# A change to a kernel

A Trainium2 kernel in raw Bass. Each change is traced through the code before it is run; then its result is given, and at the end why.

## The inputs

From the reference program:

~~~python
kernel_name = 'mk_perceiver_d2_seqx_r8_c82c2b'
~~~

The reference program's inputs, by name, type and shape:

~~~text
x: float32 [128, 32, 128]
ctx_768: float32 [128, 257, 96]
L0_xattn_Wq: float32 [128, 1024]
L0_xattn_Wk: float32 [96, 1024]
L0_xattn_Wv: float32 [96, 1024]
L0_xattn_Wo: float32 [1024, 128]
L0_xattn_bo: float32 [128]
L0_attn_Wq: float32 [128, 16, 64]
L0_attn_Wk: float32 [128, 16, 64]
L0_attn_Wv: float32 [128, 16, 64]
L0_attn_Wo: float32 [16, 64, 128]
L0_attn_proj: float32 [64, 64]
L0_attn_W1: float32 [128, 512]
L0_attn_b1: float32 [512]
L0_attn_W2: float32 [512, 128]
L0_attn_b2: float32 [128]
L0_attn_ln1_g: float32 [128]
L0_attn_ln1_b: float32 [128]
L0_attn_ln2_g: float32 [128]
L0_attn_ln2_b: float32 [128]
L0_ffn_gate_w: float32 [8, 128]
L0_ffn_w1: float32 [8, 128, 128]
L0_ffn_b1: float32 [8, 128]
L0_ffn_w2: float32 [8, 128, 128]
L0_ffn_b2: float32 [8, 128]
L0_ffn_w3: float32 [8, 128, 128]
L0_ffn_b3: float32 [8, 128]
L0_ffn_sw1: float32 [256, 128]
L0_ffn_sw2: float32 [256, 128]
L0_ffn_sw3: float32 [128, 256]
L1_xattn_q_w: float32 [128, 128]
L1_xattn_q_b: float32 [128]
L1_xattn_kv_w: float32 [96, 256]
L1_xattn_kv_b: float32 [256]
L1_xattn_proj_w: float32 [128, 128]
L1_xattn_proj_b: float32 [128]
L1_attn_Wq: float32 [128, 128]
L1_attn_Wk: float32 [128, 128]
L1_attn_Wv: float32 [128, 128]
L1_attn_Wo: float32 [128, 128]
L1_attn_bo: float32 [128]
L1_ffn_gate_w: float32 [32, 128]
L1_ffn_expert_gate: float32 [32, 64, 128]
L1_ffn_expert_up: float32 [32, 64, 128]
L1_ffn_expert_down: float32 [32, 128, 64]
L1_ffn_shared_gate_w: float32 [64, 128]
L1_ffn_shared_up_w: float32 [64, 128]
L1_ffn_shared_down_w: float32 [128, 64]
~~~

## The kernel

This version passes the check below. Parts that the changes do not touch are left out, as marked.

~~~python
from contextlib import ExitStack
import numpy as np
import concourse.bass as bass
from concourse import mybir
F32 = mybir.dt.float32
F32R = mybir.dt.float32r
ACT = mybir.ActivationFunctionType
ALU = mybir.AluOpType
AX = mybir.AxisListType
B, N, D = 128, 32, 128
P = 128
T = B * N // P
SEQ = P // N
C, CA = 96, 97
NK = 257
H = 16
# ... lines 17 to 24 left out
E0, E1 = 8, 32
# ... lines 26 to 31 left out
        sb = lambda n, s: ctx.enter_context(nc.sbuf_tensor(n, s, F32))
# ... lines 33 to 41 left out
        self.ps = ctx.enter_context(nc.psum_tensor("ps", [P, 8, 512], F32))
    def sem(self, name):
        self.sems.append(self.nc.alloc_semaphore(name))
        return self.sems[-1]
# ... lines 46 to 78 left out
def stage_xattn(nc, k, w, ctx_q, ctx_k, ctx_l, last_mask, scratch, next_loads, x_dram, ident):
    name = "l0"
    with ExitStack() as ctx:
        sb = lambda n, s: ctx.enter_context(nc.sbuf_tensor(f"{name}_{n}", s, F32))
        sem = lambda n: k.sem(f"{name}_{n}")
        ps = k.ps
# ... lines 85 to 114 left out
        S_B, W_B = 0, 4
        Q_B, Y_B, X_B = S_B, W_B, W_B + 1
# ... lines 117 to 126 left out
        counted, next_in, lp_ok, lp_set, lt_ok = sem("counted"), sem("next_in"), sem("lp_ok"), sem("lp_set"), sem("lt_ok")
# ... lines 128 to 332 left out
        def _(dve):
            def turned(t):
                dve.wait_ge(xt_mm, t + 1)
                nc.vector.tensor_copy(xnT[:, :], ps[:, X_B, 0:P]).then_inc(xt_sb, 1)
# ... lines 337 to 429 left out
        def _(act):
            def exps(u, par, again=True):
                if again:
                    act.wait_ge(lp_ok, u - 1)
                for hg in range(HG):
                    if hg % 2 == 0:
                        act.wait_ge(nm_ok, 2 * u + hg // 2 + 1)
                    nc.scalar.activation(probs[:, par % 2, hg, :], ps[:, S_B + hg, 0:NK], ACT.Exp,
                                         bias=nmax[:, par, hg:hg + 1], accum_out=den[:, par, hg:hg + 1]
# ... lines 439 to 492 left out
        def _(pool):
            def normal(u, b, j, again):
# ... lines 495 to 497 left out
                nc.gpsimd.tensor_tensor(pn[:, b % 2, :, :], probs[:, b % 2, :, 0:NK - 1],
                                        rden[:, b, :, None].to_broadcast([P, HG, NK - 1]), ALU.mult).then_inc(norm_ok, 1)
                nc.gpsimd.tensor_tensor(last_p[:, j, HG * b:HG * b + HG], probs[:, b % 2, :, NK - 1], rden[:, b, :],
                                        ALU.mult).then_inc(lp_ok, 1)
            def spread_last(t, j):
                pool.wait_ge(lt_ok, t + 1)
                nc.gpsimd.tensor_tensor(last_bd[:, j, :, :], last_pT[:, None, :].to_broadcast([P, SEQ, N]),
                                        last_m[:, :, None].to_broadcast([P, SEQ, N]), ALU.mult).then_inc(last_ok, 1)
# ... lines 506 to 515 left out
def heads_weights(nc, ctx, w, ctx_t, ctx_l, last_mask):
    sizes = {"ka": [CA, D], "va": [CA, D], "wq": [P, D], "wo": [P, D], "hm4": [P, HG], "head_mask": [P, H], "qb": [P, 1]}
    sb = lambda n, size: ctx.enter_context(nc.sbuf_tensor(f"l1_{n}", size, F32))
    bufs = {n: sb(n, size) for n, size in sizes.items()}
# ... lines 520 to 525 stand in the diff
    with ExitStack() as ctx:
        sb = lambda n, s: ctx.enter_context(nc.sbuf_tensor(f"{name}_{n}", s, F32))
        sem = lambda n: k.sem(f"{name}_{n}")
        ps = k.ps
        scale = DH1 ** -0.5
        ka, va, wq, wo, hm4, hm, qb, ctxl, last_m, ctxT = [bufs[n] for n in (
            "ka", "va", "wq", "wo", "hm4", "head_mask", "qb", "ctxl", "last_m", "ctxT")]
# ... lines 533 to 550 left out
        S_B, T_B, KV_B, O_B = 0, 4, 6, 7
# ... lines 552 to 558 left out
        cleared, lp_set, w_out, lw_in, next_in = sem("cleared"), sem("lp_set"), sem("w_out"), sem("lw_in"), sem("next_in")
# ... lines 560 to 570 left out
        def _(sp):
# ... lines 572 to 588 left out
            for dst, src in next_loads:
                sp.dma_start(dst[:], src).then_inc(next_in, 16)
# ... lines 591 to 594 left out
            sp.wait_ge(next_in, 16 * len(next_loads))
# ... lines 596 to 779 left out
        def _(act):
# ... lines 781 to 790 left out
            def exps(v, b, half):
                act.wait_ge(nm_ok, 2 * v + half + 1)
                for hg in (2 * half, 2 * half + 1):
                    nc.scalar.activation(probs[:, b, hg, :], ps[:, S_B + hg, 0:NK], ACT.Exp,
                                         bias=nmax[:, b, hg:hg + 1], accum_out=den[:, b, hg:hg + 1]
# ... lines 796 to 838 left out
        def _(pool):
            def last_keys(t, j):
                nc.gpsimd.tensor_copy(kv[:, j, :, K_W:NK], klast[:, bass.ds(SEQ * t, SEQ)][:, :, None]).then_inc(kl_ok, 1)
            def spread(t, j):
                pool.wait_ge(q_sb, t + 1)
                shape = [P, SEQ, HG, N]
                nc.gpsimd.tensor_tensor(qbd[:, j, :, :, :],
                                        qT[:, :].rearrange("p (b n) -> p b n", b=SEQ)[:, :, None, :].to_broadcast(shape),
                                        hm4[:, None, :, None].to_broadcast(shape), ALU.mult).then_inc(qbd_ok, 1)
# ... lines 848 to 874 left out
def performer_weights(nc, ctx, w):
# ... lines 876 to 879 left out
    bufs = {n: ctx.enter_context(nc.sbuf_tensor(f"enc_{n}", size, F32)) for n, size in sizes.items()}
    return bufs, [(bufs[n], w[n]) for n in sizes]
def stage_performer(nc, k, bufs, kept):
    dn = float(DH0) ** -0.25
    with ExitStack() as ctx:
        sb = lambda n, s: ctx.enter_context(nc.sbuf_tensor(f"enc_{n}", s, F32))
        ps = k.ps
# ... lines 887 to 889 left out
        w1, w2, b1, rows = [bufs[n] for n in ("w1", "w2", "b1", "rows")]
        with ExitStack() as att:
            sb = lambda n, s: att.enter_context(nc.sbuf_tensor(f"enc_{n}", s, F32))
            sbr = lambda n, s: att.enter_context(nc.sbuf_tensor(f"enc_{n}", s, F32R))
# ... lines 894 to 896 left out
            xs = sbr("xs", [P, T, 2, P])
            shift = sb("shift", [P, T])
            W_Q, W_DQ, W_K, W_DK, W_V = range(5)
            NG = T // 4
# ... lines 901 to 917 left out
            ones, allmax = sb("ones", [1, P]), sb("allmax", [1, 1])
# ... lines 919 to 921 left out
            NH = len(held)
            stored, back = [sem(f"stored{n}") for n in range(NH)], [sem(f"back{n}") for n in range(2)]
# ... lines 924 to 928 left out
            X_B, PAIRS = 6, (0, 4, 2)
# ... lines 930 to 935 left out
            heads = lambda ap: ap.rearrange("p (h d) -> p h d", h=H)
# ... lines 937 to 1088 left out
            def _(act):
# ... lines 1090 to 1125 left out
                def normal(g):
                    if g > 1:
                        act.wait_ge(xt_mm, g - 1)
                    for n in (2, 3):
                        t = 4 * g + n
                        last = nc.scalar.activation(xn4[:, g % 2, n, :], k.x[:, t, :], ACT.Identity,
                                                    bias=shift[:, t:t + 1], scale=k.rstd[:, t:t + 1])
# ... lines 1133 to 1278 left out
        with ExitStack() as net:
            sb = lambda n, s: net.enter_context(nc.sbuf_tensor(f"net_{n}", s, F32))
            sem = lambda n: k.sem(f"net_{n}")
            PART = 4
            NG = T // PART
            w1g, cols = sb("w1g", [P, FF]), bufs["cols"]
            up_bias, down_bias, b1p = sb("up_bias", [P, NF]), sb("down_bias", [P, NF]), sb("b1p", [P, NF])
            ones = sb("ones", [P, P])
            row = sb("row", [P, D])
            n4, nT = sb("n4", [P, 2, PART, D]), sb("nT", [P, 2, PART * P])
            low, m = sb("low", [P, 2, 512]), sb("m", [P, 2, 512])
            hT = sb("hT", [P, 2, NF, 512])
            f4, neg_half, part = sb("f4", [P, 2, PART, D]), sb("neg_half", [P, PART]), sb("part", [P, 5, PART])
# ... lines 1292 to 1296 left out
            T_B, U_B, Y_B = 0, 2, 6
# ... lines 1298 to 1303 left out
            def _(pe):
# ... lines 1305 to 1309 left out
                def up(g, j, c, reused):
                    if reused:
                        pe.wait_ge(h_ok, NF * g + c - NF + 1)
                    nc.tensor.matmul(ps[:, U_B + c, :], w1g[:, c * P:c * P + P], nT[:, j, :], start=True,
                                     stop=True).then_inc(up_mm, 1)
                def down(g, j, n):
                    if n == 0:
                        pe.wait_ge(h_ok, NF * g + NF)
                    for c in range(NF):
                        last = nc.tensor.matmul(ps[:, Y_B + j, n * P:n * P + D], hT[:, j, c, n * P:n * P + P],
                                                w2[:, c, :], start=c == 0, stop=c == NF - 1)
                    if n == PART - 1:
                        last.then_inc(y_mm, 1)
# ... lines 1323 to 1354 left out
            def _(dve):
                nc.vector.memset(ones[:, :], 1.0).then_inc(set_ok, 1)
# ... lines 1357 to 1380 left out
                def variances(g):
# ... lines 1382 to 1388 left out
                    nc.vector.tensor_tensor(part[:, 2, :], col(2), col(5), ALU.add).then_inc(p_ok, 1)
# ... lines 1390 to 1433 left out
            def _(act):
# ... lines 1435 to 1444 left out
                def turned(g, j):
                    act.wait_ge(tr_mm, g + 1)
                    nc.scalar.copy(nT[:, j, :], ps[:, T_B + j, :]).then_inc(tr_ok, 1)
# ... lines 1448 to 1453 left out
                def expo(g, c, reused):
# ... lines 1455 to 1457 left out
                    nc.scalar.activation(m[:, c % 2, :], low[:, c % 2, :], ACT.Exp, scale=-1.0).then_inc(m_ok, 1)
# ... lines 1459 to 1477 left out
            def _(pool):
                wide = [P, PART, D]
                def base(g, j):
                    pool.wait_ge(n_ok, PART * g + PART)
                    r, xs = part_of(res, g), part_of(k.x, g)
# ... lines 1483 to 1486 left out
                    nc.gpsimd.tensor_tensor(r, r, row[:, None, :].to_broadcast(wide), ALU.add).then_inc(base_ok, 1)
                    nc.gpsimd.tensor_tensor(xs, xs, rows[:, 4:5, :].to_broadcast(wide), ALU.add).then_inc(xb_ok, 1)
# ... lines 1489 to 1501 left out
                def added(g, j):
                    pool.wait_ge(fa_ok, g + 1)
                    n, xs = f4[:, j, :, :], part_of(k.x, g)
                    nc.gpsimd.tensor_tensor(n, n, rows[:, 3:4, :].to_broadcast(wide), ALU.mult).then_inc(g_ok, 1)
                    pool.wait_ge(g_ok, g + 1)
                    pool.wait_ge(xb_ok, g + 1)
                    nc.gpsimd.tensor_tensor(xs, n, xs, ALU.add).then_inc(x_ok, 1)
# ... lines 1509 to 1515 left out
def ranked_mask(nc, dve, count, s, gt, eq, lower, mask, n, keep, base):
# ... lines 1517 to 1521 left out
    nc.vector.tensor_tensor(eq, eq, lower[:, None, :, :].to_broadcast(shape), ALU.mult).then_inc(count, 1)
# ... lines 1523 to 1529 left out
def router_logits(nc, k, ctx, name, gate, gate_in, n_experts, logits, sb, sem):
    xn, xnT = sb("xn_r", [P, 2, D]), sb("xnT_r", [P, 2, P])
    xn_ok, xt_mm, xt_sb, lg_mm = sem("xn_ok_r"), sem("xt_mm_r"), sem("xt_sb_r"), sem("lg_mm")
    ps = k.ps
# ... lines 1534 to 1549 left out
    def scalar(act):
        with act.Fori(0, T // 2) as i:
            for j in range(2):
                act.wait_ge(xt_mm, 2 * i + j + 3)
# ... lines 1554 to 1560 stand in the diff
    with ExitStack() as ctx:
        sb = lambda n, s: ctx.enter_context(nc.sbuf_tensor(f"m0_{n}", s, F32))
        sbr = lambda n, s: ctx.enter_context(nc.sbuf_tensor(f"m0_{n}", s, F32R))
        sem = lambda n: k.sem(f"m0_{n}")
        ps = k.ps
        gate, lower = sb("gate", [P, E0]), sb("lower", [P, E0, E0])
        w1, w2, w3 = sb("w1", [P, ED]), sb("w2", [P, ED]), sb("w3", [P, ED])
        bcols = sb("bcols", [P, 3, E0])
        sw12, sw3 = sb("sw12", [P, 4 * P]), sb("sw3", [P, 2, D])
        wide = sbr("wide", [P, 4, ED])
        xn4, xf = sb("xn4", [P, 2, 4, D]), sb("xf", [P, T, P])
# ... lines 1572 to 1594 stand in the diff
        four = lambda b: ps[:, b, :].rearrange("p (t q) -> p t q", t=4)
        shared_no = lambda v: 2 * (v // UNITS) + SHARED.index(v % UNITS)
        is_shared = lambda v: v % UNITS in SHARED
        expert_no = lambda v: E0 * (v // UNITS) + v % UNITS - sum(s < v % UNITS for s in SHARED)
        unit_of = lambda n: [v for v in range(UNITS) if not is_shared(v)][n % E0] + UNITS * (n // E0)
        block = ctx.enter_context(nc.Block())
        @block.sync
        def _(sp):
            sp.dma_start(gate[:, :], w["gate"]).then_inc(g_in, 16)
            sp.dma_start(lower[:, :, :], w["lower"]).then_inc(g_in, 16)
            for dst, src in loads:
# ... lines 1606 to 1624 stand in the diff
            def route(g):
                pe.wait_ge(xf_ok, g + 1)
                for n in range(4):
                    t = 4 * g + n
                    last = nc.tensor.matmul(ps[:, L_B if g else FIRST_B, t * E0:t * E0 + E0], xf[:, t, :], gate[:, :],
                                            start=True, stop=True)
                last.then_inc(lg_mm, 1)
            def turn_gains(g, bank):
# ... lines 1633 to 1638 stand in the diff
                for n in range(4):
                    last = nc.tensor.transpose(ps[0:2 * E0, bank, n * P:n * P + P], comb[:, g % 2, n, :], k.ident[:, :])
                last.then_inc(ct_mm, 1)
            def up(v):
                g, b = v // UNITS, v % 2
                if v > 1:
                    pe.wait_ge(act_ok, v - 1)
                    if is_shared(v - 2):
                        pe.wait_ge(sh_ok, shared_no(v - 2) + 1)
                    else:
                        pe.wait_ge(g3_ok, expert_no(v - 2) + 1)
                if is_shared(v):
                    c = SHARED.index(v % UNITS)
                    pe.wait_ge(xl_ok, g + 1)
                    pe.nop(nofuse=True)
                    for half, done in ((0, g_mm), (1, u_mm)):
                        at_c = (2 * half + c) * P
                        product(nc, ps[:, 2 * half + b, :], [sw_wide[:, m, at_c:at_c + P] for m in range(2)],
                                [xg[:, g % 2, m, :] for m in range(2)]).then_inc(done, 1)
                else:
                    n = expert_no(v)
                    e = n % E0
                    pe.wait_ge(lo_ok, n + 1)
# ... lines 1662 to 1668 stand in the diff
                    c = SHARED.index(v % UNITS)
                    pe.wait_ge(sh_ok, shared_no(v) + 1)
                    if c == 0:
                        pe.wait_ge(ct_ok, min(g + 2, NG))
                        if g > 1:
# ... lines 1674 to 1680 stand in the diff
                    n = expert_no(v)
                    e = n % E0
# ... lines 1683 to 1695 stand in the diff
                for n in range(4):
                    last = nc.tensor.matmul(ps[:, ACC + g % 2, n * P:n * P + D], acc[:, g % 2, n * P:n * P + P], k.ident[:, :],
                                            start=False, stop=n == 3)
                last.then_inc(at_mm, 1)
            def consts():
                pe.wait_ge(ba_ok, 1)
                for e in range(E0):
                    last = nc.tensor.matmul(ps[:, ACC + 1, e * E0:e * E0 + E0], w2[:, e * D:e * D + D], b1_act[:, :],
                                            start=True, stop=True)
                last.then_inc(c_mm, 1)
            def turn_consts():
                pe.wait_ge(c_ok, 2)
                nc.tensor.transpose(ps[0:E0, ACC + 1, 0:P], const[:, :], k.ident[:, :]).then_inc(constT_mm, 1)
            pe.wait_ge(g_in, 32)
            for g in range(NG):
# ... lines 1711 to 1714 left out
                for n in range(4):
                    last = nc.tensor.transpose(ps[:, X_B + g % 2, n * P:n * P + P], xn4[:, g % 2, n, :], k.ident[:, :])
# ... lines 1717 to 1746 stand in the diff
            turn_back(NG - 1)
        @block.scalar
        def _(act):
            def normal(g):
                if g > 1:
                    act.wait_ge(xt_mm, g - 1)
                for n in (2, 3):
                    t = 4 * g + n
                    last = nc.scalar.activation(xn4[:, g % 2, n, :], k.x[:, t, :], ACT.Identity, bias=shift[:, t:t + 1],
                                                scale=k.rstd[:, t:t + 1])
                last.then_inc(xa_ok, 1)
            def turned(g):
                act.wait_ge(xt_mm, g + 1)
                nc.scalar.copy(xf[:, 4 * g:4 * g + 4, :], four(X_B + g % 2)).then_inc(xf_ok, 1)
            def weights_high():
                act.wait_ge(w_in, LOADED)
                for n, src in enumerate((w1, w3)):
                    nc.scalar.copy(wide[:, 2 * n, :], src[:, :]).then_inc(wh_ok, 1)
                nc.scalar.copy(sw_wide[:, 0, :], sw12[:, :]).then_inc(wh_ok, 1)
            def input_high(g):
                if g > 1:
                    act.wait_ge(u_mm, UNITS * (g - 1))
# ... lines 1769 to 1794 stand in the diff
                    nc.scalar.activation(g3[:, n % 4, :], ps[:, X3 + v % 2, :], ACT.Identity,
                                         bias=bcols[:, 2, e:e + 1]).then_inc(g3_ok, 1)
# ... lines 1797 to 1799 left out
            for g in range(NG):
                if g < NG - 1:
                    normal(g + 1)
                turned(g)
# ... lines 1804 to 1831 stand in the diff
                if g > 1:
                    dve.wait_ge(xt_mm, g - 1)
# ... lines 1834 to 1836 left out
            shape = [P, 4, E0, E0]
            def centred(t0, t1, bank, s):
                broad = [P, t1 - t0, E0]
                logits = ps[:, bank, t0 * E0:t1 * E0].rearrange("p (t e) -> p t e", e=E0)
                dve.wait_ge(lg_mm, t1 // 4)
                nc.vector.tensor_reduce(mx[:, t0:t1], logits, AX.X, ALU.max).then_inc(s, 1)
                dve.wait_ge(s, 1)
                nc.vector.tensor_tensor(lg[:, t0:t1, :], logits, mx[:, t0:t1, None].to_broadcast(broad),
                                        ALU.subtract).then_inc(s, 1)
            def scored(t0, t1, s, done):
                dve.wait_ge(done, 1)
# ... lines 1848 to 1851 left out
                nc.vector.tensor_tensor(lg[:, t0:t1, :], lg[:, t0:t1, :],
                                        mx[:, t0:t1, None].to_broadcast([P, t1 - t0, E0]), ALU.mult).then_inc(s, 1)
            def rank(g, part):
                base = RANK_OPS * g
                scores = lg[:, 4 * g:4 * g + 4, :]
                if part == 0:
                    if g == 0:
                        dve.wait_ge(st0, 5)
                        dve.wait_ge(g_in, 32)
                    elif g == 1:
                        dve.wait_ge(st, 5)
                    mine, other = scores[:, :, :, None], scores[:, :, None, :]
                    nc.vector.tensor_tensor(gt[:, :, :, :], other.to_broadcast(shape), mine.to_broadcast(shape),
                                            ALU.is_gt).then_inc(rk, 1)
                    nc.vector.tensor_tensor(eq[:, :, :, :], other.to_broadcast(shape), mine.to_broadcast(shape),
                                            ALU.is_equal).then_inc(rk, 1)
                elif part == 1:
                    dve.wait_ge(rk, base + 2)
                    nc.vector.tensor_tensor(eq[:, :, :, :], eq[:, :, :, :], lower[:, None, :, :].to_broadcast(shape),
                                            ALU.mult).then_inc(rk, 1)
                elif part == 2:
                    dve.wait_ge(rk, base + 3)
                    nc.vector.tensor_tensor(gt[:, :, :, :], gt[:, :, :, :], eq[:, :, :, :], ALU.add).then_inc(rk, 1)
                elif part == 3:
                    dve.wait_ge(rk, base + 4)
                    nc.vector.tensor_reduce(mask[:, :, :], gt[:, :, :, :], AX.X, ALU.add).then_inc(rk, 1)
                else:
                    dve.wait_ge(rk, base + 5)
                    if g > 1:
                        dve.wait_ge(ct_mm, g - 1)
                    nc.vector.tensor_scalar(comb[:, g % 2, :, 0:E0], mask[:, :, :], 2.0, 1.0, ALU.is_lt,
                                            ALU.subtract).then_inc(cb_ok, 1)
                    nc.vector.scalar_tensor_tensor(comb[:, g % 2, :, E0:2 * E0], mask[:, :, :], 2.0, scores, ALU.is_lt,
# ... lines 1885 to 1891 stand in the diff
                nc.vector.tensor_tensor(xg[:, g % 2, 1, :], turned_in(g), xg[:, g % 2, 0, :].bitcast(F32),
                                        ALU.subtract).then_inc(xl_ok, 1)
# ... lines 1894 to 1900 stand in the diff
                g, e = n // E0, n % E0
                dve.wait_ge(dn_mm, v + 1)
# ... lines 1903 to 1935 left out
            for g in range(NG - 1):
                normal(g + 1)
                if g == 1:
                    centred(0, 4, FIRST_B, st0)
                if g == 2:
                    scored(0, 4, st0, ex0_ok)
                    rank(0, 0)
                    rank(0, 1)
# ... lines 1944 to 1957 stand in the diff
                    weighed(v - 2)
                if i == 2 and g == 0:
# ... lines 1960 to 1964 left out
                if i == 5 and g:
                    count(g - 1)
# ... lines 1967 to 1979 stand in the diff
        @block.gpsimd
        def _(pool):
# ... lines 1982 to 1991 stand in the diff
                    m = n - g - 1
                    pool.wait_ge(y_ok, n + 1)
                    if m:
                        pool.wait_ge(acc_ok, m)
                    nc.gpsimd.tensor_tensor(acc[:, g % 2, :], acc[:, g % 2, :], yb[:, m % 3, :], ALU.add).then_inc(acc_ok, 1)
            def weights_low(n, src):
# ... lines 1998 to 2015 stand in the diff
    sizes = [(n, [P, D]) for n in ("wq", "wk", "wv", "wo", "bo")] + [("alibi", [P, H, N]), ("hm4", [P, HG])]
    bufs = [ctx.enter_context(nc.sbuf_tensor(f"al_{n}", size, F32)) for n, size in sizes]
    return bufs, [(b, w[n]) for b, (n, size) in zip(bufs, sizes)]
def moe1_weights(nc, ctx, w):
    cols = (E1 + 1) * I1
    sizes = {"wg": [P, cols], "wu": [P, cols], "wd": [P, E1 // 2 + 1, D], "gate": [P, E1], "lower": [P, 8, 8]}
    bufs = {n: ctx.enter_context(nc.sbuf_tensor(f"m1_{n}", size, F32)) for n, size in sizes.items()}
    loads = [(bufs[n], w[n]) for n in sizes]
    bufs["wide"] = ctx.enter_context(nc.sbuf_tensor("m1_wide", [P, 4, cols], F32R))
    return bufs, loads
def stage_alibi(nc, k, bufs, moe, next_loads):
    with ExitStack() as ctx:
        sb = lambda n, s: ctx.enter_context(nc.sbuf_tensor(f"al_{n}", s, F32))
        sem = lambda n: k.sem(f"al_{n}")
        ps = k.ps
# ... lines 2031 to 2033 left out
        next_in, wh_ok = sem("next_in"), sem("wh_ok")
        DA = DH1 + 1
# ... lines 2036 to 2049 left out
        S_B, KQ_B, V_B, O_B, X_B = 0, 4, 5, 6, 7
# ... lines 2051 to 2068 left out
        def part(n):
            return n // 2, slice(HALF * (n % 2), HALF * (n % 2) + HALF)
        @block.sync
        def _(sp):
            for dst, src in next_loads:
                sp.dma_start(dst[:], src).then_inc(next_in, 16)
            sp.wait_ge(next_in, 16 * len(next_loads))
        @block.tensor
        def _(pe):
# ... lines 2078 to 2110 left out
            def step(t, j, has):
# ... lines 2112 to 2118 left out
                if has(3):
                    pe.wait_ge(xn_ok, t + 4)
                    nc.tensor.transpose(ps[:, X_B, 0:P], xn[:, :], k.ident[:, :]).then_inc(xt_mm, 1)
# ... lines 2122 to 2129 left out
                if has(-1):
# ... lines 2131 to 2133 left out
                    nc.tensor.matmul(ps[:, X_B, W_AT:W_AT + D], aT[:, :], wo[:, :], start=True, stop=True).then_inc(wo_mm, 1)
# ... lines 2135 to 2140 left out
        def _(act):
# ... lines 2142 to 2144 left out
            def step(t, j, has):
                if has(3):
                    act.wait_ge(xt_mm, t + 4)
                if has(-1):
                    act.wait_ge(at_mm, t)
                    nc.scalar.copy(aT[:, :], ps[:, X_B, A_AT:A_AT + P]).then_inc(at_ok, 1)
                if has(3):
                    nc.scalar.copy(xnT[:, 1 - j, :], ps[:, X_B, 0:P]).then_inc(xt_sb, 1)
# ... lines 2153 to 2156 left out
                if has(2):
                    act.wait_ge(kq_mm, t + 3)
                    nc.scalar.copy(kq[:, :, :], ps[:, KQ_B, 0:2 * P].rearrange("p (a q) -> p a q", a=2)).then_inc(kq_ok, 1)
# ... lines 2160 to 2164 left out
                if not has(4) and has(0):
                    m, cols = part(t + 4 - T)
                    if t == T - 4:
                        act.wait_ge(next_in, 16 * len(next_loads))
                    nc.scalar.copy(wide[:, 2 * m, cols], raw[m][:, cols]).then_inc(wh_ok, 1)
# ... lines 2170 to 2175 left out
        def _(dve):
# ... lines 2177 to 2189 left out
            def residual(t):
# ... lines 2191 to 2193 left out
                nc.vector.tensor_tensor(xt, ps[:, X_B, W_AT:W_AT + D], xt, ALU.add).then_inc(x_ok, 1)
# ... lines 2195 to 2202 left out
            def divide(t):
                dve.wait_ge(o_mm, t + 1)
                src = ps[:, O_B, 0:H * DA].rearrange("p (h d) -> p h d", h=H)
                nc.vector.reciprocal(rec[:, :, None], src[:, :, DH1:DA]).then_inc(rec_ok, 1)
# ... lines 2207 to 2240 left out
def stage_moe1(nc, k, bufs, out_dram, comb_d):
    NX, NG, NCH, RANK_OPS = E1 + 1, T // 4, E1 // 2 + 1, 14
    NV, TURN_AT, LAG = NG * NCH, 10, 2
    BLOCKS = [(0, 2), (2, 6), (6, 12), (12, NCH)]
    with ExitStack() as ctx:
        sb = lambda n, s: ctx.enter_context(nc.sbuf_tensor(f"m1_{n}", s, F32))
        sbr = lambda n, s: ctx.enter_context(nc.sbuf_tensor(f"m1_{n}", s, F32R))
        sem = lambda n: k.sem(f"m1_{n}")
        ps = k.ps
        wd, wide, gate, lower = [bufs[n] for n in ("wd", "wide", "gate", "lower")]
        xs = sbr("xs", [P, T, 2, P])
# ... lines 2252 to 2258 left out
        comb, ct, cb = sb("comb", [P, T, NX]), sb("ct", [NX, 512]), sb("cb", [P, NCH, 512])
        sg, hh = sb("sg", [P, 2, 512]), sb("hh", [P, 3, 512])
        (ln, sh_ok, xv_ok, xa_ok, xt_mm, xf_ok, xh_ok, xl_ok, lg_mm, sg_sc, ones_ok, rk) = [sem(n) for n in (
            "ln sh_ok xv_ok xa_ok xt_mm xf_ok xh_ok xl_ok lg_mm sg_sc ones_ok rk").split()]
        (g_mm, u_mm, sg_ok, hh_ok, h_ok, dn_mm, cb_ok, ct_mm, ct_ok, ct_out, x_ok, stored) = [sem(n) for n in (
            "g_mm u_mm sg_ok hh_ok h_ok dn_mm cb_ok ct_mm ct_ok ct_out x_ok stored").split()]
        back = [sem(f"back{n}") for n in range(len(BLOCKS))]
        GU_B, CT_B, ACC = 0, 4, 6
        X_B, L_B, FIRST_B = 0, 2, 5
        turned_in = lambda g: xf[:, 4 * g:4 * g + 4, :]
# ... lines 2269 to 2275 left out
        def _(sp):
# ... lines 2277 to 2282 left out
            def spread(g, n):
                a, b = BLOCKS[n]
                whole = min(b, NCH - 1)
                if g:
                    sp.wait_ge(h_ok, NCH * (g - 1) + b)
                for two in range(2):
                    src = pairs[two, a:whole, 512 * g:512 * g + 512]
                    sp.dma_start(cb[I1 * two:I1 * two + I1, a:whole, :],
                                 src[None, :, :].to_broadcast([I1, whole - a, 512])).then_inc(back[n], 16)
                if b > whole:
                    src = comb_d[E1:NX, 512 * g:512 * g + 512]
                    sp.dma_start(cb[0:I1, whole, :], src.to_broadcast([I1, 512])).then_inc(back[n], 16)
# ... lines 2295 to 2306 left out
        def _(pe):
# ... lines 2308 to 2314 left out
            def turn_combined(g):
                pe.wait_ge(cb_ok, g + 1)
                if g:
                    pe.wait_ge(ct_ok, g)
# ... lines 2319 to 2322 left out
            def up(v, g, c):
                rows, b = rows_of(c), GU_B + 2 * (v % 2)
                if c == 0:
                    pe.wait_ge(xl_ok, g + 1)
                if v > 1:
                    pe.wait_ge(hh_ok, v - 1)
                pe.nop(nofuse=True)
                for half, done in ((0, g_mm), (1, u_mm)):
                    product(nc, ps[0:rows, b + half, :], [wide[:, 2 * half + m, c * P:c * P + rows] for m in range(2)],
                            [group(m, g) for m in range(2)]).then_inc(done, 1)
            def down(v, g, c):
                rows = rows_of(c)
                pe.wait_ge(h_ok, v + 1)
                if c == 0 and g > 1:
                    pe.wait_ge(x_ok, g - 1)
                pe.nop(nofuse=True)
                for n in range(4):
                    last = nc.tensor.matmul(ps[:, ACC + g % 2, n * P:n * P + D], hh[0:rows, v % 3, n * P:n * P + P],
                                            wd[0:rows, c, :], start=c + n == 0, stop=c == NCH - 1 and n == 3)
                last.then_inc(dn_mm, 1)
# ... lines 2343 to 2369 left out
        def _(act):
# ... lines 2371 to 2378 left out
            def turned(g):
                act.wait_ge(xt_mm, g + 1)
                nc.scalar.copy(turned_in(g), four(X_B + g % 2)).then_inc(xf_ok, 1)
# ... lines 2382 to 2385 left out
            def combined_out(g):
                act.wait_ge(ct_mm, g + 1)
                if g:
                    act.wait_ge(ct_out, 16 * g)
                nc.scalar.copy(ct[:, :], ps[0:NX, CT_B, :]).then_inc(ct_ok, 1)
            def silu(v, g, c):
# ... lines 2392 to 2395 left out
                nc.scalar.activation(sg[0:rows, v % 2, :], ps[0:rows, GU_B + 2 * (v % 2), :], ACT.Silu).then_inc(sg_ok, 1)
# ... lines 2397 to 2414 left out
        def _(dve):
# ... lines 2416 to 2421 left out
            def low(g):
                dve.wait_ge(xh_ok, g + 1)
                nc.vector.tensor_tensor(group(1, g), turned_in(g), group(0, g).bitcast(F32),
                                        ALU.subtract).then_inc(xl_ok, 1)
            def rank(g, part):
# ... lines 2427 to 2449 left out
                elif part == 5:
                    dve.wait_ge(rk, base + 7)
                    nc.vector.tensor_tensor(by_eight(ms[:, :, :]), by_eight(of(sc)),
                                            gm[:, :, :, None].to_broadcast([P, 4, 8, 4]), ALU.mult).then_inc(rk, 1)
# ... lines 2454 to 2480 left out
            def up(v, g, c):
                rows = rows_of(c)
                dve.wait_ge(sg_ok, v + 1)
                dve.wait_ge(u_mm, v + 1)
                if v > 2:
                    dve.wait_ge(dn_mm, v - 2)
                nc.vector.tensor_tensor(hh[0:rows, v % 3, :], ps[0:rows, GU_B + 2 * (v % 2) + 1, :], sg[0:rows, v % 2, :],
                                        ALU.mult).then_inc(hh_ok, 1)
            def out(g):
                dve.wait_ge(dn_mm, NCH * g + NCH)
# ... lines 2491 to 2493 left out
            nc.vector.memset(comb[:, :, E1:NX], 1.0).then_inc(ones_ok, 1)
# ... lines 2495 to 2519 left out
        def _(pool):
            def high(g):
                pool.wait_ge(xf_ok, g + 1)
                nc.gpsimd.tensor_copy(group(0, g), turned_in(g)).then_inc(xh_ok, 1)
            def weigh(v, g, c):
                rows, n = rows_of(c), block_of(c)
                pool.wait_ge(hh_ok, v + 1)
                pool.wait_ge(back[n], 16 * (3 if n == len(BLOCKS) - 1 else 2) * (g + 1))
                if v and (c == 0 or c == NCH - 1):
                    pool.wait_ge(h_ok, v)
                h = hh[0:rows, v % 3, :]
                nc.gpsimd.tensor_tensor(h, h, cb[0:rows, c, :], ALU.mult).then_inc(h_ok, 1)
            for g in range(NG):
                high(g)
            for v, g, c in units:
                weigh(v, g, c)
def program(nc, d, out, scratch, kept, combined):
    with ExitStack() as ctx:
        k = Core(nc, ctx)
        with ExitStack() as layer0:
            enc, enc_loads = performer_weights(nc, layer0, {n[2:]: a for n, a in d.items() if n.startswith("e_")})
            stage_xattn(nc, k, {n[3:]: a for n, a in d.items() if n.startswith("a0_")},
                        d["ctx_q"], d["ctx_k"], d["ctx_l"], d["last_mask1"], scratch, enc_loads, d["x"], d["ident"])
            stage_performer(nc, k, enc, kept)
        k.clear_sems()
# ... lines 2545 to 2552 stand in the diff
            stage_alibi(nc, k, al, moe, moe_loads)
            stage_moe1(nc, k, moe, out, combined)
def layout(v):
# ... lines 2556 to 2559 left out
    ca = np.concatenate([c, np.ones((B, NK, 1), f)], axis=2).reshape(T, SEQ, NK, CA)
    ctx_t = ca.transpose(0, 3, 1, 2).reshape(T, CA, SEQ * NK)[:, :C]
    ctx_q = np.tile(ctx_t.reshape(T, NQ, N, SEQ * NK).transpose(0, 2, 1, 3), (1, HG, 1, 1)).reshape(T, P, NQ * SEQ * NK)
    ctx_k = ca[:, :, :256, :C].reshape(T, SEQ, 8, N, C).transpose(0, 3, 1, 2, 4).reshape(T, N, SEQ * 8 * C)
    ctx_k = np.tile(ctx_k, (1, HG, 1))
    ctx_l = ca[:, :, 256].reshape(B, CA).T
# ... lines 2566 to 2570 left out
    d["a0_wkT"] = two(pad(np.asarray(v["L0_xattn_Wk"]).T))
    d["a0_wvT"] = two(pad(np.asarray(v["L0_xattn_Wv"]).T))
    d["a0_wo"] = two(np.asarray(v["L0_xattn_Wo"]))
# ... lines 2574 to 2579 stand in the diff
    d["a1_hm4"] = np.tile(np.repeat(np.eye(HG, dtype=f), DH1, axis=0), (HG, 1))
    d["a1_qb"] = np.asarray(v["L1_xattn_q_b"])[:, None]
    d["a1_bo"] = np.tile(np.asarray(v["L1_xattn_proj_b"])[None, None], (1, T, 1))
    d["last_mask1"] = last_mask.copy()
# ... lines 2584 to 2596 left out
    up = lambda n: np.asarray(v[n]).transpose(2, 0, 1).reshape(D, -1)
# ... lines 2598 to 2620 left out
def kernel(**inputs):
# ... lines 2622 to 2630 left out
    combined = nc.dram_tensor("combined", (E1 + 1, B * N), F32, kind="Internal").ap()
# ... lines 2632 to 2634 left out
~~~

## The check

Each version is built for the chip and then run in the instruction-level simulator with its race detector on. The run must end, and the outputs must be finite and agree with the reference within bounds. A version can fail by a data race, a semaphore race, a deadlock, NaN or inf, wrong values, a read of memory that it has not written, or a refusal by the build. The simulator fills memory that was never written with NaN and refuses most reads of bytes that still belong to an earlier tile. The race detector takes semaphore waits and drains, with what follows from them, as order. Queue order serves between TensorE's matmuls and transposes, except in the row-tile case below; on another engine it does not order a compute instruction's write after an earlier compute instruction's read, whatever the distance. It also counts as data races, when nothing orders them, two engines on one PSUM bank and 32-partition quadrant, reads included; two matmuls from different row tiles of one tiling mode into one bank and quadrant; and two Pool instructions in which different Q7 cores both read or both write the same 16 partitions, the cores being counted from each operand's start partition. A wait on an engine's compute instruction covers its earlier compute instructions. Most reads of SBUF or PSUM bytes last written under another tensor's name are refused, padding included.

## Change 1, to the kernel above

~~~diff
--- before.py
+++ after.py
@@ -520,6 +520,7 @@
     bufs["ctxl"], bufs["last_m"], bufs["ctxT"] = sb("ctxl", [CA, B]), sb("last_m", [P, SEQ]), sb("ctxT", [CA, 3, SEQ * NK])
     loads = [(bufs[n], w[n]) for n in sizes] + [(bufs["ctxl"], ctx_l), (bufs["last_m"], last_mask)]
     loads += [(bufs["ctxT"][0:C, j, :], ctx_t[t]) for t, j in ((0, 2), (1, 1))]
+    loads += [(bufs["ctxT"][C:CA, :, :], w["ones"])]
     return bufs, loads
 def stage_heads(nc, k, w, bufs, ctx_t, scratch, next_loads):
     name = "l1"
@@ -1554,7 +1555,7 @@
                 act.wait_ge(lg_mm, 2 * i + j + 1)
                 nc.scalar.copy(xnT[:, j, :], ps[:, j, 0:P]).then_inc(xt_sb, 1)
     return tensor, vector, scalar, lg_mm
-def stage_moe0(nc, k, w, next_loads, next_ones, gains_d):
+def stage_moe0(nc, k, w, next_loads, gains_d):
     ED, NG, UNITS = E0 * D, T // 4, 10
     NV, RANK_OPS = NG * UNITS, 5
     SHARED = (4, 9)
@@ -1572,23 +1573,23 @@
         shift, mx = sb("shift", [P, T]), sb("mx", [P, T])
         lg = sb("lg", [P, T, E0])
         gt, eq, mask = sb("gt", [P, 4, E0, E0]), sb("eq", [P, 4, E0, E0]), sb("mask", [P, 4, E0])
-        comb, ct, cb = sb("comb", [P, 2, 4, 2 * E0]), sb("ct", [2 * E0, 2, 512]), sb("cb", [P, 2, E0, 512])
+        comb, ct, cb = sb("comb", [P, 2, 4, 2 * E0]), sb("ct", [2 * E0, 3, 512]), sb("cb", [P, 2, E0, 512])
         b1_act, const, const_T = sb("b1_act", [P, E0]), sb("const", [P, E0]), sb("const_T", [E0, D])
         sw_wide, xg = sbr("sw_wide", [P, 2, 4 * P]), sbr("xg", [P, 2, 2, 512])
         xh_ok, xl_ok = sem("xh_ok"), sem("xl_ok")
-        xw, xs = sb("xw", [P, 3, 512]), sbr("xs", [P, 3, 2, 512])
-        hh, g3 = sb("hh", [P, 3, 512]), sb("g3", [P, 4, 512])
+        xw, xs = sb("xw", [P, 4, 512]), sbr("xs", [P, 4, 2, 512])
+        hh, g3 = sb("hh", [P, 4, 512]), sb("g3", [P, 4, 512])
         yb, acc = sb("yb", [P, 3, 512]), sb("acc", [P, 2, 512])
         (g_in, w_in, ln, sh_set, xv_ok, xa_ok, xt_mm, xf_ok, lg_mm, st0, ex0_ok, st, ex_ok, rk) = [
             sem(n) for n in "g_in w_in ln sh_set xv_ok xa_ok xt_mm xf_ok lg_mm st0 ex0_ok st ex_ok rk".split()]
         wh_ok, wl_ok, ba_ok, c_mm, c_ok, ct_ready = [sem(n) for n in "wh_ok wl_ok ba_ok c_mm c_ok ct_ready".split()]
-        constT_mm, next_in, row_ok = sem("constT_mm"), sem("next_in"), sem("row_ok")
+        constT_mm, next_in = sem("constT_mm"), sem("next_in")
         cb_ok, ct_mm, ct_ok, ct_out = sem("cb_ok"), sem("ct_mm"), sem("ct_ok"), sem("ct_out")
-        back = [sem("back0"), sem("back1")]
+        back = [sem(f"back{n}") for n in range(4)]
         (xw_ok, hi_ok, lo_ok, g_mm, u_mm, act_ok, g3_ok, sh_ok, dn_mm, y_ok, acc_ok, at_mm, x_ok) = [sem(n) for n in (
             "xw_ok hi_ok lo_ok g_mm u_mm act_ok g3_ok sh_ok dn_mm y_ok acc_ok at_mm x_ok").split()]
         H1, X3, X2, ACC = 0, 2, 4, 6
-        X_B, L_B, FIRST_B = 0, 2, 3
+        X_B, L_B, FIRST_B = 0, X2 + 1, X2
         loads = [(w1, w["w1"]), (w3, w["w3"]), (bcols, w["bcols"]), (sw12, w["sw12"]), (w2, w["w2"]), (sw3, w["sw3"])]
         LOADED = 16 * len(loads)
         turned_in = lambda g: xf[:, 4 * g:4 * g + 4, :].rearrange("p t q -> p (t q)")
@@ -1606,19 +1607,19 @@
                 sp.dma_start(dst[:], src).then_inc(w_in, 16)
             def spread(g):
                 sp.wait_ge(ct_ok, g + 1)
-                sp.dma_start(gains_d[0:E0, 512 * g:512 * g + 512], ct[E0:2 * E0, g % 2, :]).then_inc(ct_out, 16)
+                sp.dma_start(gains_d[0:E0, 512 * g:512 * g + 512], ct[E0:2 * E0, g % 3, :]).then_inc(ct_out, 16)
                 sp.wait_ge(ct_out, 16 * g + 16)
                 if g > 1:
                     sp.wait_ge(xw_ok, E0 * (g - 1))
-                for n in range(2):
-                    src = gains_d[4 * n:4 * n + 4, 512 * g:512 * g + 512]
-                    sp.dma_start(cb[:, g % 2, 4 * n:4 * n + 4, :],
-                                 src[None, :, :].to_broadcast([P, 4, 512])).then_inc(back[n], 16)
-            spread(0)
-            for dst, src in next_loads:
-                sp.dma_start(dst[:], src).then_inc(next_in, 16)
-            for g in range(1, NG):
+                for n in range(4):
+                    src = gains_d[2 * n:2 * n + 2, 512 * g:512 * g + 512]
+                    sp.dma_start(cb[:, g % 2, 2 * n:2 * n + 2, :],
+                                 src[None, :, :].to_broadcast([P, 2, 512])).then_inc(back[n], 16)
+            for g in range(NG):
                 spread(g)
+                if g == 1:
+                    for dst, src in next_loads:
+                        sp.dma_start(dst[:], src).then_inc(next_in, 16)
             sp.wait_ge(next_in, 16 * len(next_loads))
         @block.tensor
         def _(pe):
@@ -1633,6 +1634,8 @@
                 pe.wait_ge(cb_ok, 2 * g + 2)
                 if g:
                     pe.wait_ge(ct_ok, g)
+                if g == 2:
+                    pe.wait_ge(ct_ready, 1)
                 if g > 2:
                     pe.wait_ge(x_ok, g - 2)
                 pe.nop(nofuse=True)
@@ -1662,7 +1665,7 @@
                     pe.nop(nofuse=True)
                     for half, done in ((0, g_mm), (1, u_mm)):
                         product(nc, ps[:, 2 * half + b, :], [wide[:, 2 * half + m, e * P:e * P + P] for m in range(2)],
-                                [xs[:, n % 3, m, :] for m in range(2)]).then_inc(done, 1)
+                                [xs[:, n % 4, m, :] for m in range(2)]).then_inc(done, 1)
             def down(v):
                 g = v // UNITS
                 if is_shared(v):
@@ -1674,7 +1677,7 @@
                             pe.wait_ge(x_ok, g - 1)
                         pe.nop(nofuse=True)
                     for n in range(4):
-                        last = nc.tensor.matmul(ps[:, ACC + g % 2, n * P:n * P + D], hh[:, v % 3, n * P:n * P + P],
+                        last = nc.tensor.matmul(ps[:, ACC + g % 2, n * P:n * P + D], hh[:, v % 4, n * P:n * P + P],
                                                 sw3[:, c, :], start=c + n == 0, stop=False)
                     last.then_inc(dn_mm, 1)
                 else:
@@ -1683,13 +1686,13 @@
                     pe.wait_ge(act_ok, v + 1)
                     if n > 1:
                         pe.wait_ge(y_ok, n - 1)
-                    nc.tensor.matmul(ps[:, X2 + n % 2, :], w2[:, e * D:e * D + D], hh[:, v % 3, :],
+                    nc.tensor.matmul(ps[:, X2 + n % 2, :], w2[:, e * D:e * D + D], hh[:, v % 4, :],
                                      start=True, stop=True).then_inc(dn_mm, 1)
             def subtract_consts(g):
                 if g == 0:
                     pe.wait_ge(ct_ready, 1)
                 for n in range(4):
-                    nc.tensor.matmul(ps[:, ACC + g % 2, n * P:n * P + D], ct[0:E0, g % 2, n * P:n * P + P], const_T[:, :],
+                    nc.tensor.matmul(ps[:, ACC + g % 2, n * P:n * P + D], ct[0:E0, g % 3, n * P:n * P + P], const_T[:, :],
                                      start=False, stop=False)
             def turn_back(g):
                 pe.wait_ge(acc_ok, (E0 - 1) * (g + 1))
@@ -1717,30 +1720,34 @@
                 last.then_inc(xt_mm, 1)
                 if g:
                     route(g - 1)
-                if g == 5:
+                if g == 3:
                     turn_gains(0, ACC)
             route(NG - 1)
             pe.wait_ge(xf_ok, NG)
             pe.wait_ge(w_in, LOADED)
             pe.wait_ge(wl_ok, 3)
-            for v in range(NV):
+            for v in range(0, NV, 2):
                 g, i = v // UNITS, v % UNITS
-                if v < 2:
+                up(v)
+                up(v + 1)
+                if v == 2:
+                    pe.wait_ge(st0, 2)
                     pe.wait_ge(st, 2)
-                up(v)
-                if v > 1:
+                if v:
                     down(v - 2)
-                if i == 1 and g:
+                    down(v - 1)
+                if i == 0 and g:
                     subtract_consts(g - 1)
-                if i == 3 and g:
+                if i == 2 and g:
                     turn_back(g - 1)
                 if g == 0:
                     if i == 2:
+                        turn_gains(1, ACC)
                         consts()
                     if i == 4:
                         turn_consts()
-                if i == (2 if g else 3) and g < NG - 1:
-                    turn_gains(g + 1, ACC + g % 2)
+                if i == 8 and g < NG - 2:
+                    turn_gains(g + 2, ACC + (g + 1) % 2)
             down(NV - 2)
             down(NV - 1)
             subtract_consts(NG - 1)
@@ -1769,26 +1776,26 @@
                 nc.scalar.copy(xg[:, g % 2, 0, :], turned_in(g)).then_inc(xh_ok, 1)
             def gains_out(g):
                 act.wait_ge(ct_mm, g + 1)
-                if g > 1:
-                    act.wait_ge(ct_out, 16 * g - 16)
-                    act.wait_ge(dn_mm, UNITS * (g - 1) + 1)
-                nc.scalar.copy(ct[:, g % 2, :], ps[0:2 * E0, ACC + max(g - 1, 0) % 2, :]).then_inc(ct_ok, 1)
+                if g > 2:
+                    act.wait_ge(ct_out, 16 * g - 32)
+                    act.wait_ge(dn_mm, UNITS * (g - 2) + 3)
+                nc.scalar.copy(ct[:, g % 3, :], ps[0:2 * E0, ACC + max(g - 1, 0) % 2, :]).then_inc(ct_ok, 1)
             def high(n):
                 act.wait_ge(xw_ok, n + 1)
-                if n > 2:
-                    act.wait_ge(u_mm, unit_of(n - 3) + 1)
-                nc.scalar.copy(xs[:, n % 3, 0, :], xw[:, n % 3, :]).then_inc(hi_ok, 1)
+                if n > 3:
+                    act.wait_ge(u_mm, unit_of(n - 4) + 1)
+                nc.scalar.copy(xs[:, n % 4, 0, :], xw[:, n % 4, :]).then_inc(hi_ok, 1)
             def activated(v):
                 act.wait_ge(g_mm, v + 1)
-                if v > 2:
-                    act.wait_ge(dn_mm, v - 2)
+                if v > 3:
+                    act.wait_ge(dn_mm, v - 3)
                 from_up = ps[:, H1 + v % 2, :]
                 if is_shared(v):
-                    nc.scalar.activation(hh[:, v % 3, :], from_up, ACT.Silu).then_inc(act_ok, 1)
+                    nc.scalar.activation(hh[:, v % 4, :], from_up, ACT.Silu).then_inc(act_ok, 1)
                 else:
                     n = expert_no(v)
                     e = n % E0
-                    nc.scalar.activation(hh[:, v % 3, :], from_up, ACT.Silu, bias=bcols[:, 0, e:e + 1]).then_inc(act_ok, 1)
+                    nc.scalar.activation(hh[:, v % 4, :], from_up, ACT.Silu, bias=bcols[:, 0, e:e + 1]).then_inc(act_ok, 1)
                     act.wait_ge(u_mm, v + 1)
                     if n > 3:
                         act.wait_ge(y_ok, n - 3)
@@ -1804,28 +1811,30 @@
                 if g == 1:
                     act.wait_ge(st0, 2)
                     nc.scalar.activation(lg[:, 0:4, :], lg[:, 0:4, :], ACT.Exp).then_inc(ex0_ok, 1)
-                if g == 3:
+                if g == 2:
                     weights_high()
-                if g == 5:
+                if g == 4:
                     gains_out(0)
+            high(0)
+            high(1)
             act.wait_ge(st, 2)
             nc.scalar.activation(lg[:, 4:T, :], lg[:, 4:T, :], ACT.Exp).then_inc(ex_ok, 1)
+            input_high(0)
             nc.scalar.activation(b1_act[:, :], bcols[:, 0, :], ACT.Silu).then_inc(ba_ok, 1)
-            high(0)
-            high(1)
-            input_high(0)
             for v in range(NV):
                 g, i = v // UNITS, v % UNITS
-                if i == 7 and g < NG - 1:
-                    input_high(g + 1)
                 if v + 2 < NV and not is_shared(v + 2):
                     high(expert_no(v + 2))
                 activated(v)
-                if i == (3 if g else 4) and g < NG - 1:
-                    gains_out(g + 1)
-                if v == 6:
+                if v == 5:
                     act.wait_ge(constT_mm, 1)
                     nc.scalar.copy(const_T[:, :], ps[0:E0, ACC + 1, 0:P]).then_inc(ct_ready, 1)
+                if v == 3:
+                    gains_out(1)
+                if i == 9 and g < NG - 2:
+                    gains_out(g + 2)
+                if i == 7 and g < NG - 1:
+                    input_high(g + 1)
         @block.vector
         def _(dve):
             def normal(g):
@@ -1885,7 +1894,7 @@
                                                    ALU.mult).then_inc(cb_ok, 1)
             def low(n):
                 dve.wait_ge(hi_ok, n + 1)
-                nc.vector.tensor_tensor(xs[:, n % 3, 1, :], xw[:, n % 3, :], xs[:, n % 3, 0, :].bitcast(F32),
+                nc.vector.tensor_tensor(xs[:, n % 4, 1, :], xw[:, n % 4, :], xs[:, n % 4, 0, :].bitcast(F32),
                                         ALU.subtract).then_inc(lo_ok, 1)
             def input_low(g):
                 dve.wait_ge(xh_ok, g + 1)
@@ -1894,7 +1903,7 @@
             def shared(v):
                 dve.wait_ge(act_ok, v + 1)
                 dve.wait_ge(u_mm, v + 1)
-                h = hh[:, v % 3, :]
+                h = hh[:, v % 4, :]
                 nc.vector.tensor_tensor(h, ps[:, X3 + v % 2, :], h, ALU.mult).then_inc(sh_ok, 1)
             def weighed(v):
                 n = expert_no(v)
@@ -1944,14 +1953,16 @@
                 if g == 3:
                     for part in (2, 3, 4):
                         rank(0, part)
-            centred(4, T, L_B, st)
             low(0)
             low(1)
+            centred(4, T, L_B, st)
             scored(4, T, st, ex_ok)
             for v in range(NV):
                 g, i = v // UNITS, v % UNITS
-                if v + 2 < NV and not is_shared(v + 2):
-                    low(expert_no(v + 2))
+                if v % 2 == 0:
+                    for m in (v + 2, v + 3):
+                        if m < NV and not is_shared(m):
+                            low(expert_no(m))
                 if is_shared(v):
                     shared(v)
                 if v > 1 and not is_shared(v - 2):
@@ -1967,13 +1978,14 @@
                 if g == 0:
                     if i == 0:
                         rank(1, 0)
+                        rank(1, 1)
                     if i == 1:
-                        for part in (1, 2, 3, 4):
+                        for part in (2, 3, 4):
                             rank(1, part)
                     if i == 3:
                         consts()
-                if i > 4 and g < NG - 2:
-                    rank(g + 2, i - 5)
+                if 2 < i < 8 and g < NG - 2:
+                    rank(g + 2, i - 3)
             weighed(NV - 2)
             out(NG - 1)
             count(NG - 1)
@@ -1982,10 +1994,10 @@
             def weigh(n):
                 g, e = n // E0, n % E0
                 pool.wait_ge(xf_ok, g + 1)
-                pool.wait_ge(back[e // 4], 16 * g + 16)
-                if n > 2:
-                    pool.wait_ge(lo_ok, n - 2)
-                nc.gpsimd.tensor_tensor(xw[:, n % 3, :], turned_in(g), cb[:, g % 2, e, :], ALU.mult).then_inc(xw_ok, 1)
+                pool.wait_ge(back[e // 2], 16 * g + 16)
+                if n > 3:
+                    pool.wait_ge(lo_ok, n - 3)
+                nc.gpsimd.tensor_tensor(xw[:, n % 4, :], turned_in(g), cb[:, g % 2, e, :], ALU.mult).then_inc(xw_ok, 1)
             def summed(n):
                 g, e = n // E0, n % E0
                 if e:
@@ -1998,18 +2010,16 @@
                 pool.wait_ge(wh_ok, n + 1)
                 nc.gpsimd.tensor_tensor(wide[:, 2 * n + 1, :], src[:, :], wide[:, 2 * n, :].bitcast(F32),
                                         ALU.subtract).then_inc(wl_ok, 1)
-            nc.gpsimd.memset(next_ones, 1.0).then_inc(row_ok, 1)
-            pool.wait_ge(row_ok, 1)
             for n, src in enumerate((w1, w3)):
                 weights_low(n, src)
             pool.wait_ge(wh_ok, 3)
             nc.gpsimd.tensor_tensor(sw_wide[:, 1, :], sw12[:, :], sw_wide[:, 0, :].bitcast(F32),
                                     ALU.subtract).then_inc(wl_ok, 1)
-            for n in range(3):
+            for n in range(4):
                 weigh(n)
             for v in range(NV + 3):
-                if v + 3 < NV and not is_shared(v + 3) and expert_no(v + 3) > 2:
-                    weigh(expert_no(v + 3))
+                if v + 4 < NV and not is_shared(v + 4) and expert_no(v + 4) > 3:
+                    weigh(expert_no(v + 4))
                 if v > 2 and not is_shared(v - 3):
                     summed(expert_no(v - 3))
 def alibi_weights(nc, ctx, w):
@@ -2545,8 +2555,7 @@
         with ExitStack() as layer1:
             heads, heads_loads = heads_weights(nc, layer1, {n[3:]: a for n, a in d.items() if n.startswith("a1_")},
                                                d["ctx_t"], d["ctx_l"], d["last_mask1"])
-            stage_moe0(nc, k, {n[2:]: a for n, a in d.items() if n.startswith("m_")}, heads_loads, heads["ctxT"][C:CA, :, :],
-                       combined)
+            stage_moe0(nc, k, {n[2:]: a for n, a in d.items() if n.startswith("m_")}, heads_loads, combined)
             al, al_loads = alibi_weights(nc, layer1, {n[2:]: a for n, a in d.items() if n.startswith("s_")})
             stage_heads(nc, k, {n[3:]: a for n, a in d.items() if n.startswith("a1_")}, heads, d["ctx_t"], scratch, al_loads)
             moe, moe_loads = moe1_weights(nc, layer1, {n[2:]: a for n, a in d.items() if n.startswith("g_")})
@@ -2574,6 +2583,7 @@
     d["a0_bo"] = np.tile(np.asarray(v["L0_xattn_bo"])[None, None], (1, T, 1))
     kv = np.concatenate([np.asarray(v["L1_xattn_kv_w"]), np.asarray(v["L1_xattn_kv_b"])[None]], axis=0)
     d["a1_ka"], d["a1_va"] = kv[:, :D], kv[:, D:]
+    d["a1_ones"] = np.ones((1, 3, SEQ * NK), f)
     d["a1_wq"] = np.asarray(v["L1_xattn_q_w"])
     d["a1_wo"] = np.asarray(v["L1_xattn_proj_w"])
     d["a1_head_mask"] = np.repeat(np.eye(H, dtype=f), DH1, axis=0)
~~~

### Trace

1. Diff, in order:
- `heads_weights`: a load of `w["ones"]` into `ctxT[C:CA]`; the Pool memset, `next_ones` and `row_ok` go; `layout` gains `a1_ones`.
- Buffers: `ct` 2→3 slots; `xw`, `xs`, `hh` 3→4. `back` 2→4 semaphores. `FIRST_B`=4, `L_B`=5 (were 3, 2).
- SP: `spread` sends four DMAs of two gains each; `next_loads` move after `spread(1)`.
- PE: units in pairs, up, up, down, down; `turn_gains`, `subtract_consts`, `turn_back` move.
- ACT: `gains_out(1)` at v=3, `gains_out(g+2)` at i=9; `high(0)`, `high(1)` and `input_high(0)` move.
- DVE: `low` in pairs; ranks move to i=3..7.
- Pool: `weigh` one unit further ahead, waiting `back[e // 2]`.

2. Ones row. Partition 96 of `ctxT`, 3·1028 floats, now arrives by DMA under the same name; `a1_ones` is (1, 3, 1028). The load is in `heads_loads`, and `sp.wait_ge(next_in, 16 * len(next_loads))` counts it. Shapes agree.

3. Space. Growth is 2+2+4+2 = 10 KiB. The printed stage buffers come to 159552 bytes per partition and the heads buffers to 14996, so 174548. Core's allocations are left out; `k.x` (T·D floats) adds 16384. A second tensor of that size plus `ident` would give 207828 against about 212,800. No total can be formed, and nothing printed goes over.

4. Logit banks. Does `down(0)` overwrite bank 4 while DVE reads logits? `up(0)` and `up(1)` use banks 0, 2 and 1, 3; banks 0 and 1 are freed by `pe.wait_ge(xf_ok, NG)`. Bank 4 is first written at v=2, after waits for `st0` 2 and `st` 2, the `subtract` of each `centred`. That line closes it.

5. Rings. Four experts span five units.
- `high(n)` waits `u_mm` for `unit_of(n - 4)`, the last reader of `xs[n % 4]`.
- `activated(v)` waits `dn_mm` v-3, so `down(v-4)` is done.
- `weigh(n)` waits `lo_ok` n-3, so `low(n-4)` is done, and it had waited `hi_ok`.
- `ct[g % 3]`: `ct_out` 16g-32 covers spread g-3; `dn_mm` 10(g-2)+3 follows `subtract_consts(g-3)`, issued at i=0 of group g-2.
All four match their depth.

6. Cycles among engines? Trip v=2: `up(3)` needs `lo_ok` 4, from DVE trip 0, which needs `high(3)` in ACT trip 1, after `activated(0)`; `up(0)` is already issued. Then `turn_gains(1)` needs `cb_ok` 4, from DVE trip 1. `gains_out(1)` is in ACT trip 3, before `down(4)` asks `ct_ok` 2 in PE trip 6. Middle: PE trip 18 issues `up(18)`, `up(19)`, two downs, `turn_gains(3)`; ACT trip 19 needs only those. End: `turn_gains(7)` is in PE trip 58, and `rank(7, 4)` in DVE trip 57. The `input_low` and `out` call sites are left out. No cycle shows.

7. Accumulator banks. `turn_gains(2)` writes bank 7 after `ct_ready`; `turn_gains(g+2)` for g≥1 writes bank 6+(g+1)%2 after `x_ok` g, which covers `out(g-1)`. Group g+1 starts that bank only after `ct_ok` g+3. `subtract_consts(g-1)` at i=0 follows `down(10g-1)`, with its group still open. The order holds.

8. DMA semaphores. Each `back[n]` receives one +16 per spread. Can two spreads be in flight on one of them? `spread(1)` waits `ct_ok` 2 and `ct_out` 32; `if g > 1` skips the `xw_ok` wait. `ct_ok` 2 comes from `gains_out(1)` in ACT trip 3. That trip's `high(expert_no(5))` is `high(4)`, which waits `xw_ok` 5. So `weigh(0)` to `weigh(4)` are done, and `back[0]`, `back[1]`, `back[2]` have been seen at 16.

9. `back[3]` is first waited by `weigh(6)`, in Pool trip v=3 (unit 7). Nothing ahead of `gains_out(1)` needs it: PE trip 2 reaches `lo_ok` 4 and DVE trip 1 reaches `low(3)`. So `spread(1)` can issue its `back[3]` DMA with `spread(0)`'s not known to have landed. Then `pool.wait_ge(back[e // 2], ...)`, now `back[3]` ≥ 16, can be met by either DMA.

10. Before the change, `back[1]` covered e=4..7, and `gains_out(1)` in ACT trip 4 followed `high(5)`, so `weigh(4)` had already seen `back[1]` at 16. The split and the earlier gains removed that chain.

11. Later groups. `spread(2)` waits `ct_ok` 3, from ACT trip 9, after `high(9)` (unit 11): `weigh(9)` has seen only `back[0]` at 32. Its own `xw_ok` 8 covers group 0 alone. So `spread(2)` adds to `back[1]`, `back[2]` and `back[3]` while the +16 of `spread(1)` on them is unwaited, and `weigh(10)`'s wait `back[1]` ≥ 32 can be filled by the wrong DMA. The same recurs for every later spread that `gains_out(g + 2)` releases.

12. Does the gains DMA of `spread(g)`, whose `ct_out` SP waits on, close this? It sits behind the previous broadcasts on SP's queue. The Trainium skill states that completion is not FIFO per issuing engine; that a later DMA on fewer engines says nothing about an earlier one's others; and that two DMAs in flight should not share a semaphore. The gains source has 8 rows, so at most 8 engines. Queue position does not order them.

13. The same gap leaves `weigh(6)`'s read of `cb[:, 0, 6, :]` unordered with its write, as a consequence of the ambiguous wait.

14. Weighing. Rings, banks and progress close. The fault met first is the shared increment on `back[3]` by `spread(0)` and `spread(1)`, then on `back[1]` to `back[3]` from `spread(2)`. It lies in the order relation, not in likely timing, since the first broadcast would normally land long before. The forecast is a semaphore race; the doubt is whether the detector treats DMAs of one queue as ordered.

Verdict before the run: it fails with a semaphore race (chance of passing: 30 in 100).

### Result

The version failed with a semaphore race.

~~~text
SemaphoreRace: SP (I-7075) increments semaphore 131:m0_back3 from 16 to 32 and is not ordered after Pool (I-9878)'s wait for it >= 16, which can be met by SP (I-7068) (incremented it to 16) and also by this update: on hardware the wait may pass after either.
~~~

## Trying a fix

Step 9 found it: I-7068 and I-7075 are the `back[3]` broadcasts of `spread(0)` and `spread(1)`, I-9878 Pool's wait for 16. Steps 10 and 11 give the origin and recurrence. SP must order each increment after the counted one, on all four semaphores.

~~~diff
--- before.py
+++ after.py
@@ -1613,4 +1613,6 @@
                     sp.wait_ge(xw_ok, E0 * (g - 1))
                 for n in range(4):
+                    if g:
+                        sp.wait_ge(back[n], 16 * g)
                     src = gains_d[2 * n:2 * n + 2, 512 * g:512 * g + 512]
                     sp.dma_start(cb[:, g % 2, 2 * n:2 * n + 2, :],
~~~

Before `spread(g)` adds to `back[n]`, SP now waits for all `g` earlier increments, so Pool's wait cannot be met by a later DMA. The awaited broadcasts are already issued and need no engine, so no cycle arises; space and counts stay. The earlier race may have hidden a fault in later groups or at left-out call sites, but the recounted rings and accumulator banks hold, so a pass is likely. Chance of passing: 84 in 100.

The patched version passed the check.

The pass, not repeated on a chip, confirms the cause and shows that the race hid no other fault that the check sees. The wait before each broadcast cures the race on `back[3]`, and at step 11's places on `back[1]` to `back[3]`. On `back[0]` it is not needed: the `high` ahead of each `gains_out` in the unit loop already covers Pool's waits on it. Given up is the overlap of two groups' broadcasts on one `back[n]`. For `spread(1)` the waits on `back[0]` to `back[2]` repeat order that step 8 found. No run shows whether `spread(2)` would have raced alone.

## Why change 1 failed

An increment that a `>=` wait did not count, but that could help to meet it in place of a counted one, must be ordered after that wait or after the increments the wait counted. `spread` and `weigh` share one counter per pair of gains across all groups, so the next group's increment needs one of the two. Before the change the first came through `gains_out` and `high`, as step 10 shows; the patch supplies the second.

A chip could be harmed: the Trainium skill's page "DMA: Bandwidth & Descriptors" says engines finish independently and two DMAs in flight on one semaphore can fill the count early, leaving stale data. That needs a late first broadcast; not run.

The trace in hindsight. The forecast before the run was right. Step 9 decided it, with step 8's chain that clears the other three semaphores for `spread(1)`.

The result settles the doubt in step 14: the place of two DMAs on SP's queue does not order the later one's increment after the earlier one's.

Step 11's further race, `spread(2)` against unmet waits on `back[1]` to `back[3]`, follows from the code but is not in the message. Step 10 is wrong to give the earlier gains a part in removing the chain for `spread(1)`: the split alone does it. With the old `back[1]`, `high(4)` in trip 3 would still cover `weigh(4)`'s wait; with the split, `high(5)` in trip 4 would still reach no wait on `back[3]`. The earlier gains count only for the later spreads.

Step 6 is also wrong that ACT trip 19 needs only the work of PE trip 18: its `high(17)` waits `xw_ok` 18 from Pool as well. The patched run ends, so no cycle came of it.

Step 3 could form no total and step 6 lacked the `input_low` and `out` call sites; the verdict rested on neither.

To carry over. When a change splits a DMA's completion semaphore into finer ones or lets the next round issue earlier, check for each semaphore that the next increment is ordered after every wait on the old value or after the increments that those waits count; otherwise, before issuing the next, wait for the earlier DMA or for the engine that waited on it, or use one semaphore per buffer slot where the slot's reuse already gives that order.
